# A change to a kernel

A Trainium2 kernel in raw Bass. Each change is traced through the code before it is run; then its result is given, and at the end why.

## The inputs

From the reference program:

~~~python
kernel_name = 'mk_early_fusion_d1_tok_img512_r4_0fade8'
~~~

The reference program's inputs, by name, type and shape:

~~~text
x: float32 [64, 3, 224, 224]
txt: float32 [64, 77, 128]
L0_tok_conv_w: float32 [768, 128]
L0_tok_conv_b: float32 [128]
L0_tok_cls_token: float32 [1, 1, 128]
L0_tok_pos_embed: float32 [1, 197, 128]
L0_tok_ln1_w: float32 [4, 128]
L0_tok_ln1_b: float32 [4, 128]
L0_tok_qkv_w: float32 [4, 128, 384]
L0_tok_qkv_b: float32 [4, 384]
L0_tok_proj_w: float32 [4, 128, 128]
L0_tok_proj_b: float32 [4, 128]
L0_tok_ln2_w: float32 [4, 128]
L0_tok_ln2_b: float32 [4, 128]
L0_tok_fc1_w: float32 [4, 128, 256]
L0_tok_fc1_b: float32 [4, 256]
L0_tok_fc2_w: float32 [4, 256, 128]
L0_tok_fc2_b: float32 [4, 128]
L0_tok_norm_w: float32 [128]
L0_tok_norm_b: float32 [128]
L0_attn_q_w: float32 [128, 128]
L0_attn_kv_w: float32 [256, 128]
L0_ffn_ln_g: float32 [128]
L0_ffn_ln_b: float32 [128]
L0_ffn_w_r: float32 [8, 128]
L0_ffn_b_r: float32 [8]
L0_ffn_W1: float32 [8, 128, 512]
L0_ffn_b1: float32 [8, 512]
L0_ffn_W2: float32 [8, 512, 128]
L0_ffn_b2: float32 [8, 128]
~~~

## The kernel

This version passes the check below. Parts that the changes do not touch are left out, as marked.

~~~python
from contextlib import ExitStack
import concourse.bass as bass
# ... lines 3 to 8 stand in the diff
P = 128
BATCH = 64
HALF = BATCH // 2
DEPTH = 4
DIM = 128
HEADS = 8
HD = DIM // HEADS
# ... lines 16 to 19 left out
NPATCH = GRID * GRID
NTOK = NPATCH + 1
TXT = 77
EXPERTS = 8
# ... lines 24 to 26 left out
NVIT = 2 * RT
NALL = TXT + NVIT
ROWS = (TXT, RT, RT)
PIX = PATCH // 2
# ... lines 31 to 36 stand in the diff
G_ALL = G_EXP + 6
LEAD = 2
class Step:
    def __init__(self, i, u):
        if u >= SLOTS:
            i, u = i + 1, u - SLOTS
        elif u < 0:
            i, u = i - 1, u + SLOTS
        self.i, self.u = i, u
        self.n = i * SLOTS + u
        self.k = self.n if isinstance(i, int) else None
# ... lines 48 to 57 stand in the diff
            order.append(("T", n + LEAD))
        if n:
            order.append(("E0", n - 1))
        if n + LEAD < BATCH:
# ... lines 62 to 82 stand in the diff
        self.cross = cross
        self.tiles = ([(0, TXT, TXT, 0), (1, RT, RT, TXT), (2, RT, RT - 1, TXT + RT)] if cross
                      else [(1, RT, RT, 0), (2, RT, RT - 1, RT)])
        self.nq = NALL if cross else NVIT
        self.nk = self.nq - 1
        self.hpu = 1 if cross else 2
        self.upt = HEADS // self.hpu
# ... lines 90 to 102 stand in the diff
        self.exp_ready = sem(tag + "exp_ready")
        self.pv_done = sem(tag + "pv_done")
        self.out_ready = sem(tag + "out_ready")
        self.link = sem(tag + "link")
        self.bias_added = sem(tag + "bias_added")
    def kv(self, s):
        return s.at(1 if s.u % 2 == 0 else -1) if self.cross else s
    def last_kv(self, s):
        return s.at(1) if self.cross and s.u % 2 == 0 else s
def fusion_kernel(nc, d, out):
    with ExitStack() as ctx:
        def sb(name, shape, dt=F32):
            return ctx.enter_context(nc.sbuf_tensor(name, shape, dt))
        def sem(name):
# ... lines 117 to 132 stand in the diff
        wfc1 = sb("wfc1", [P, HID])
        wfc2 = sb("wfc2", [P, 2, DIM])
        vec_a = sb("vec_a", [P, 5])
# ... lines 136 to 139 left out
        qbias = sb("qbias", [P, 1])
        wx = sb("wx", [P, 3 * DIM])
        norm_rows = sb("norm_rows", [P, 2, DIM])
        vec_f = sb("vec_f", [P, 2 + EXPERTS * 4])
        w_r = sb("w_r", [P, EXPERTS])
        b_r = sb("b_r", [P, EXPERTS])
        br2 = sb("br2", [P, 2 * EXPERTS])
# ... lines 147 to 162 stand in the diff
        probs = sb("probs", [P, 4, 2 * NVIT])
        oT = sb("oT", [P, 2, NALL])
        rec = sb("rec", [P, 2, HEADS])
        on = sb("on", [P, 2 * DIM])
        onT = sb("onT", [P, NVIT])
        gT = att[:, 0:4 * NVIT].rearrange("p (s c n) -> p s c n", s=2, c=2)
        bn = sb("bn", [P, 3, 6])
        ag = sb("ag", [P, 3, 2])
# ... lines 171 to 178 stand in the diff
        ga = att[:, 2 * NG:3 * NG]
        gb = att[:, 3 * NG:4 * NG]
# ... lines 181 to 187 stand in the diff
        outp = [ctx.enter_context(nc.psum_tensor(f"outp{i}", [P, 512], F32)) for i in range(2)]
        const_in = sem("const_in")
# ... lines 190 to 192 left out
        conv_done = sem("conv_done")
        conv_taken = sem("conv_taken")
        emb_done = sem("emb_done")
        emb_link = sem("emb_link")
# ... lines 197 to 238 left out
        X = Attention(True, sem)
        def h_tile(b, t, rows=None):
# ... lines 241 to 250 left out
        block = ctx.enter_context(nc.Block())
        @block.sync
        def _(sp):
            def const(dst, src):
                sp.dma_start(dst, src).then_inc(const_in, 16)
# ... lines 256 to 262 stand in the diff
                    const(wconv[half * SHIFT:half * SHIFT + CROWS, :, :], d["conv_w"][half])
                const(on[0:RT, 0:DIM], d["pos"][0:RT, :])
                const(on[0:RT - 1, DIM:2 * DIM], d["pos"][RT:NTOK, :])
                const(probs[1:RT, 0, 0:DIM], d["conv_b"].partition_broadcast(RT - 1))
# ... lines 267 to 292 left out
            def load_attention(l):
                sp.dma_start(wqkv[:, :], d["qkv_w"][bass.ds(l, 1)].rearrange("o k n -> (o k) n")).then_inc(wa_in, 16)
                sp.dma_start(wproj[:, :], d["proj_w"][bass.ds(l, 1)].rearrange("o k n -> (o k) n")).then_inc(wa_in, 16)
                sp.dma_start(vec_a[:, :], d["vec"][bass.ds(l, 1), :, 0:5].rearrange("o k n -> (o k) n")).then_inc(wa_in, 16)
                sp.dma_start(row_a[0:RT, :], d["rows"][bass.ds(l * 2, 1), :].broadcast_to([RT, DIM])).then_inc(wa_in, 16)
            def load_mlp(l):
                sp.dma_start(wfc1[:, :], d["fc1_w"][bass.ds(l, 1)].rearrange("o k n -> (o k) n")).then_inc(wm_in, 16)
                sp.dma_start(wfc2[:, :, :], d["fc2_w"][bass.ds(l, 1)].rearrange("o (c k) n -> (o k) c n", c=2)).then_inc(wm_in, 16)
                sp.dma_start(vec_m[:, :], d["vec"][bass.ds(l, 1), :, 5:VBIAS].rearrange("o k n -> (o k) n")).then_inc(wm_in, 16)
                sp.dma_start(row_m[0:RT, :], d["rows"][bass.ds(l * 2 + 1, 1), :].broadcast_to([RT, DIM])).then_inc(wm_in, 16)
            with nc.allow_non_contiguous_dma(reason="small rows of constants"):
                load_attention(0)
                load_mlp(0)
                with sp.Fori(1, DEPTH) as l:
                    sp.wait_ge(A.link, l * (A.tail * BATCH))
# ... lines 308 to 314 stand in the diff
                sp.wait_ge(e_acc, b * EXPERTS + (EXPERTS + 2))
                for t, lo, rows in ((0, NTOK, TXT), (1, 0, RT), (2, RT, RT - 1)):
                    sp.dma_start(out[bass.ds(b, 1), lo:lo + rows, :].rearrange("o p n -> (o p) n"),
                                 h_tile(b, t, rows)).then_inc(out_done, 16)
            sp.wait_ge(out_done, 16 * 3 * BATCH)
        @block.tensor
        def _(pe):
            pe.wait_ge(const_in, 16 * CONSTS)
            pe.wait_ge(setup_v, 2)
            def conv(b, u, first):
# ... lines 325 to 328 left out
                for q in range(PIX):
                    mm = pe.matmul(misc[u][:, 0:NPATCH], wconv[0:SHIFT + CROWS, q, :],
                                   img[0:SHIFT + CROWS, :, :, q], start=(q == 0), stop=(q == PIX - 1))
                mm.then_inc(conv_done, 1)
            def embed(b, u, first):
                pe.wait_ge(conv_taken, b + 1)
                if not first:
                    pe.wait_ge(emb_link, b * 7 - 13)
                for t in range(2):
                    mm = pe.transpose(plain[u][0:RT, t * DIM:(t + 1) * DIM],
                                      eT[:, u, t * RT:(t + 1) * RT], ident[:, :])
                mm.then_inc(emb_done, 1)
# ... lines 341 to 347 left out
                embed(i * 2, 0, False)
                embed(i * 2 + 1, 1, False)
# ... lines 350 to 357 stand in the diff
                            mm = pe.transpose(misc[bank][:, col:col + rows], xn[0:rows, s.u % 2, t, :],
                                              ident[0:rows, 0:rows])
                    elif name == "V":
                        for t, (_, rows, _, col) in enumerate(T.tiles):
                            mm = pe.matmul(misc[bank][0:rows, t * DIM:(t + 1) * DIM], y[:, col:col + rows], wv,
# ... lines 363 to 389 stand in the diff
                    mm = pe.transpose(low[:, t * P:t * P + rows], negm[0:rows, s.u % 2, t, :],
                                      identb[0:rows, 0:rows])
# ... lines 392 to 415 stand in the diff
                rows = T.tiles[t][2]
                for j in range(T.hpu):
                    hd = (w % T.upt) * T.hpu + j
                    lo = GROUP * (hd % 4)
                    mm = pe.matmul(outp[hd // 4][lo:lo + GROUP, 0:T.nq], vaug[0:rows, T.kv(s).u, t, hd, :],
                                   probs[0:rows, w % 4, j * T.nq:(j + 1) * T.nq],
# ... lines 422 to 429 stand in the diff
                    for c in range(2):
                        mm = pe.transpose(misc[bank][0:rows, (2 * k + c) * P:(2 * k + c + 1) * P],
                                          oT[:, c, col:col + rows], ident[:, :])
                mm.then_inc(T.job_done[bank], 1)
            def end_job(T, s, base, j):
                name = f"E{j}"
                if T.cross:
                    back(T, s, base, [j], name)
                    return
# ... lines 439 to 448 stand in the diff
                                          ident[0:RT, 0:RT])
                    else:
                        mm = pe.matmul(misc[bank][0:RT, t * DIM:(t + 1) * DIM], onT[:, t * RT:(t + 1) * RT],
                                       wproj[:, :], start=True, stop=True)
                mm.then_inc(T.job_done[bank], 1)
            def attention(T, base, w_all):
# ... lines 455 to 460 stand in the diff
                def step(s):
                    ahead = s.k is None or s.k + LEAD < BATCH
                    more = s.k is None or s.k + 1 < BATCH
                    for w in range(T.units):
# ... lines 465 to 468 left out
                        if w == 2 and ahead:
                            project(T, s.at(LEAD), base, "QKV", wq, wk, wv)
                        if w == 3 and s.k != 0:
# ... lines 472 to 477 stand in the diff
                        if more:
                            for x in T.slots[w]:
# ... lines 480 to 591 left out
            def experts(n, more):
                pe.wait_ge(e_y, n + 1)
                for e in range(EXPERTS):
# ... lines 595 to 603 left out
                    if e == 2:
                        pe.wait_ge(e_gs, n + 1)
                        for t, (_, rows, _, col) in enumerate(X.tiles):
                            mm = pe.matmul(misc[1][0:rows, t * DIM:(t + 1) * DIM], gateT[0:EXPERTS, col:col + rows],
# ... lines 608 to 620 left out
        def _(act):
            act.wait_ge(const_in, 16 * CONSTS)
            act.wait_ge(setup_v, 2)
            with act.Fori(0, HALF) as i:
                for u in range(2):
                    act.wait_ge(conv_done, i * 2 + (u + 1))
                    act.activation(eT[:, u, 1:1 + NPATCH], misc[u][:, 0:NPATCH], ACT.Copy).then_inc(conv_taken, 1)
            def deviation(src):
# ... lines 629 to 636 stand in the diff
                y = yT[:, s.u % 2, 0:T.nq]
                if T.cross:
                    act.activation(y, ps[:, 0:T.nq], ACT.Copy).then_inc(taken, 1)
# ... lines 640 to 656 stand in the diff
                first = 0
                if T.cross:
                    act.activation(vaug[0:TXT, s.u, 0, :, 0:HD], v[0:TXT, 0], ACT.Copy)
                    first = 1
                act.activation(vaug[0:RT, s.u, first:first + 2, :, 0:HD], v[0:RT, first:first + 2],
                               ACT.Copy).then_inc(taken, 1)
            def take_max(T, s, base):
                ps, taken = take(T, s, base, "M")
                low = ps[:, :].bitcast(BF16)
                first, col = 0, 0
                if T.cross:
                    act.activation(mT[:, s.u % 2, 0:TXT], low[:, 0:TXT], ACT.Copy)
                    first, col = 1, TXT
                act.activation(mT[:, s.u % 2, col:col + 2 * RT].rearrange("p (t n) -> p t n", t=2),
                               low[:, first * P:(first + 2) * P].rearrange("p (t n) -> p t n", t=2)[:, :, 0:RT],
                               ACT.Copy).then_inc(taken, 1)
            def take_output(T, s, base):
                act.wait_ge(T.pv_done, (base * BATCH + (s.n + 1)) * T.units)
                for c in range(2):
                    ins = act.activation(oT[:, c, 0:T.nq], outp[c][:, 0:T.nq], ACT.Copy)
                ins.then_inc(T.out_ready, 1)
            def exp_unit(T, s, base, w):
                act.wait_ge(T.score_ready, (base * BATCH + s.n) * T.units + (w + 1))
                if not (s.k == 0 and w < 4):
                    act.wait_ge(T.pv_done, (base * BATCH + s.n) * T.units + (w - 3))
                rows = T.tiles[w // T.upt][2]
                act.activation(probs[0:rows, w % 4, 0:T.hpu * T.nq], score[w % 2][0:rows, 0:T.hpu * T.nq],
                               ACT.Exp).then_inc(T.exp_ready, 1)
# ... lines 685 to 692 stand in the diff
                    for w in range(T.units):
# ... lines 694 to 703 stand in the diff
                    take_output(T, s, base)
                def take_heads(T, s, base):
                    ps, taken = take(T, s, base, "E1")
                    act.activation(onT[:, :], ps[:, 0:NVIT], ACT.Copy).then_inc(taken, 1)
# ... lines 708 to 716 left out
            def mlp(l):
                def norm(n, u):
                    act.wait_ge(m_t, l * BATCH + n + 1)
                    act.activation(yT[:, u, 0:NVIT], misc[u][:, 0:NVIT], ACT.Identity, bias=vec_m[:, 1:2],
                                   scale=vec_m[:, 0:1]).then_inc(m_y, 1)
                def gelu(n, u):
                    act.wait_ge(m_f1, l * BATCH + n + 1)
                    for c in range(2):
                        ins = act.activation(gT[:, u, c, :], plain[u][:, c * NVIT:(c + 1) * NVIT], ACT.Gelu,
# ... lines 726 to 766 left out
            def expert_gelus(n):
                for e in range(EXPERTS):
                    for c in range(4):
                        act.wait_ge(e_f1, n * 32 + (4 * e + c + 1))
                        act.activation(hidT[:, e % 2, c, :], plain[c % 2][:, 0:NALL], ACT.Gelu,
                                       bias=vec_f[:, 2 + 4 * e + c:3 + 4 * e + c]).then_inc(e_g, 1)
# ... lines 773 to 779 left out
        def _(dve):
# ... lines 781 to 788 left out
            dve.memset(gateT[:, :], 0.0).then_inc(e_g, 1)
            dve.memset(rec[:, :, :], 0.0).then_inc(e_acc, 1)
            dve.memset(bn[:, :, :], 0.0).then_inc(e_acc, 1)
            for T in (A, X):
                for free in (*T.job_taken, T.out_ready):
# ... lines 794 to 799 stand in the diff
                              ALU.add).then_inc(setup_v, 1)
            dve.wait_ge(setup_v, 2)
            dve.wait_ge(txt_in, 16)
            def stats(b, tiles, link, v):
                dve.sem_inc(passed_v, 1)
                for t in tiles:
                    ins = dve.bn_stats(bn[0:ROWS[t], t, :], h_tile(b, t))
                ins.then_inc(link, 1)
                dve.wait_ge(link, v + 1)
                dve.sem_inc(passed_v, 1)
                for t in tiles:
                    ins = dve.bn_aggr(ag[0:ROWS[t], t, :], bn[0:ROWS[t], t, :])
                ins.then_inc(link, 1)
                dve.wait_ge(link, v + 2)
# ... lines 814 to 816 left out
            with dve.Fori(0, HALF) as i:
                for u in range(2):
                    b = i * 2 + u
                    dve.wait_ge(emb_done, b + 1)
                    dve.tensor_tensor(h_image(b), plain[u][0:RT, 0:2 * DIM],
                                      posb[0:RT, :, :].rearrange("p t n -> p (t n)"), ALU.add).then_inc(emb_link, 1)
                    dve.wait_ge(emb_link, b * 7 + 1)
                    stats(b, [1, 2], emb_link, b * 7 + 1)
                    stats(b, [0], emb_link, b * 7 + 4)
            def invert(count):
                dve.wait_ge(sd_ready, count)
                dve.reciprocal(rs[0:RT, :], sd[0:RT, :]).then_inc(rs_ready, 1)
                dve.wait_ge(rs_ready, count)
            def normalise(b, slot, tiles, scale):
                for k, t in enumerate(tiles):
                    ins = dve.tensor_scalar(xn[0:ROWS[t], slot, k, :], h_tile(b, t), mean(b, t), stat(scale, b, t),
# ... lines 833 to 862 stand in the diff
                rows = T.tiles[t][1]
                h0 = (w % T.upt) * T.hpu
                src = plain[w % 2][0:rows, :].rearrange("p (j n) -> p j n", j=2)[:, :, 0:T.nk] if T.hpu == 2 \
# ... lines 866 to 868 left out
            def end_image(T, s, base):
                ps, taken, _ = take(T, s, base, "E0")
                v = base * (T.tail * BATCH) + s.n * T.tail
                o = ps[0:RT, 0:512].rearrange("p (t h x) -> p t h x", t=2, h=HEADS)
                dve.reciprocal(rec[0:RT, :, :].unsqueeze(3), o[:, :, :, HD:HD + 1]).then_inc(T.link, 1)
                dve.wait_ge(T.link, v + 1)
# ... lines 875 to 877 left out
            def end_projected(T, s, base):
                ps, taken, count = take(T, s, base, "E2")
# ... lines 880 to 884 left out
            def end_cross(T, s, base, j):
                ps, taken, count = take(T, s, base, f"E{j}")
                v = s.n * T.tail + 5 * j
                t, rows, _, _ = T.tiles[j]
                o = ps[0:rows, 0:256].rearrange("p (h x) -> p h x", h=HEADS)
                dve.reciprocal(rec[0:rows, 0, :].unsqueeze(2), o[:, :, HD:HD + 1]).then_inc(T.link, 1)
                dve.wait_ge(T.link, v + 1)
                dve.tensor_tensor(on[0:rows, 0:DIM].rearrange("p (d h) -> p h d", h=HEADS), o[:, :, 0:HD],
                                  rec[0:rows, 0, :].unsqueeze(2).to_broadcast([rows, HEADS, HD]),
                                  ALU.mult).then_inc(taken, 1)
                dve.wait_ge(taken, count)
                b = s.sample
                dve.tensor_tensor(h_tile(b, t), h_tile(b, t), on[0:rows, 0:DIM], ALU.add).then_inc(T.link, 1)
                dve.wait_ge(T.link, v + 2)
                stats(b, [t], T.link, v + 2)
            def attention(T, base):
# ... lines 901 to 908 stand in the diff
                def step(s):
                    inner = s.k is None
                    for w in range(T.units):
                        if w == 1 and s.k != 0:
                            if T.cross:
# ... lines 914 to 926 stand in the diff
                            else:
# ... lines 928 to 933 stand in the diff
                for u in range(SLOTS):
                    step(Step(0, u))
                with dve.Fori(1, BATCH // SLOTS - 1) as i:
# ... lines 937 to 947 left out
            def mlp(l):
# ... lines 949 to 952 left out
                def residual(n, u):
# ... lines 954 to 956 left out
                    dve.tensor_tensor(h_image(n), score[u][0:RT, 0:2 * DIM], h_image(n), ALU.add).then_inc(m_link, 1)
# ... lines 958 to 964 left out
                        norm(i * 2 + (u + 3), (u + 1) % 2)
                        residual(i * 2 + u, u)
# ... lines 967 to 972 stand in the diff
                dve.tensor_scalar(qbias[:, :], vec_a[:, 2:3], float(HD) ** -0.5, None, ALU.mult).then_inc(fold_v, 1)
                dve.wait_ge(fold_pe, l + 1)
                dve.tensor_tensor(row_a[0:RT, :], plain[0][0:RT, 0:DIM], row_a[0:RT, :], ALU.add).then_inc(fold_done, 1)
# ... lines 976 to 980 left out
            def final_norm(n):
                for t in (1, 2):
                    ins = dve.tensor_scalar(h_tile(n, t), h_tile(n, t), mean(n, t), stat(rs, n, t),
                                            ALU.subtract, ALU.mult)
                ins.then_inc(n_xn, 1)
# ... lines 986 to 1067 left out
            def experts(n, more):
# ... lines 1069 to 1083 left out
                for e in range(EXPERTS):
# ... lines 1085 to 1087 left out
                    dve.wait_ge(e_f2, n * EXPERTS + (e + 1))
                    dve.wait_ge(e_acc, n * EXPERTS + (e + 2))
                    for t in range(3):
                        ins = dve.scalar_tensor_tensor(
# ... lines 1092 to 1094 left out
                    ins.then_inc(e_acc, 1)
            expert_rows(0)
            with dve.Fori(0, BATCH - 1) as b:
                experts(b, True)
            experts(BATCH - 1, False)
# ... lines 1100 to 1114 stand in the diff
                return pool.tensor_tensor(image, image, row.unsqueeze(1).to_broadcast([RT, 2, DIM]), ALU.add)
            def add_output_bias(T, s, base):
                if T.cross:
                    return
# ... lines 1119 to 1131 stand in the diff
                with pool.Fori(1, BATCH // SLOTS - 1) as i:
                    for u in range(SLOTS):
                        step(Step(i, u))
# ... lines 1135 to 1144 left out
            with pool.Fori(0, BATCH) as b:
# ... lines 1146 to 1149 left out
                pool.tensor_tensor(image, image, norm_rows[0:RT, 0, :].unsqueeze(1).to_broadcast(wide),
                                   ALU.mult).then_inc(n_w, 1)
                pool.wait_ge(n_w, b + 1)
                pool.sem_inc(passed_p, 1)
                pool.tensor_tensor(image, image, norm_rows[0:RT, 1, :].unsqueeze(1).to_broadcast(wide),
                                   ALU.add).then_inc(n_h, 1)
            attention(X, 0)
def kernel(**inputs):
# ... lines 1158 to 1160 left out
    a = {k: np.asarray(v) for k, v in inputs.items()}
    t = {k[len("L0_tok_"):]: v for k, v in a.items() if k.startswith("L0_tok_")}
    f = {k[len("L0_ffn_"):]: v for k, v in a.items() if k.startswith("L0_ffn_")}
# ... lines 1164 to 1170 stand in the diff
        "conv_w": conv,
        "conv_b": t["conv_b"],
        "cls": t["cls_token"].reshape(1, DIM),
# ... lines 1174 to 1185 left out
        "b_r": f["b_r"],
        "w1": f["W1"],
# ... lines 1188 to 1194 stand in the diff
    }
    nc = bacc.Bacc("TRN2", target_bir_lowering=False, num_devices=1)
# ... lines 1197 to 1205 left out
~~~

## The check

Each version is built for the chip and then run in the instruction-level simulator with its race detector on. The run must end, and the outputs must be finite and agree with the reference within bounds. A version can fail by a data race, a semaphore race, a deadlock, NaN or inf, wrong values, a read of memory that it has not written, or a refusal by the build. The simulator fills memory that was never written with NaN and refuses most reads of bytes that still belong to an earlier tile. The race detector takes semaphore waits and drains, with what follows from them, as order. Queue order serves between TensorE's matmuls and transposes, except in the row-tile case below; on another engine it does not order a compute instruction's write after an earlier compute instruction's read, whatever the distance. It also counts as data races, when nothing orders them, two engines on one PSUM bank and 32-partition quadrant, reads included; two matmuls from different row tiles of one tiling mode into one bank and quadrant; and two Pool instructions in which different Q7 cores both read or both write the same 16 partitions, the cores being counted from each operand's start partition. A wait on an engine's compute instruction covers its earlier compute instructions. Most reads of SBUF or PSUM bytes last written under another tensor's name are refused, padding included.

## Change 1, to the kernel above

~~~diff
--- before.py
+++ after.py
@@ -3,6 +3,7 @@
 from concourse import mybir
 F32 = mybir.dt.float32
 BF16 = mybir.dt.bfloat16
+F16 = mybir.dt.float16
 ALU = mybir.AluOpType
 ACT = mybir.ActivationFunctionType
 AX = mybir.AxisListType
@@ -31,6 +32,9 @@
 CROWS = 3 * PATCH
 SHIFT = 64
 GROUP = 32
+PAIRS = HEADS // 2
+PART = 64
+NPAD = 276
 VBIAS = 9
 SLOTS = 4
 G_EXP = 19
@@ -48,10 +52,10 @@
         self.sample = i * (SLOTS // 2) + (u // 2 + HALF * (u % 2))
     def at(self, d):
         return Step(self.i, self.u + d)
-def job_order():
+def job_order(spread):
     order = []
     for m in range(LEAD):
-        order += [("T", m), ("Q", m), ("K", m), ("V", m)]
+        order += [(name, m) for name in ("T", "Q", "K", "V", *spread)]
     order.append(("M", 0))
     for n in range(BATCH):
         if n + LEAD < BATCH:
@@ -62,21 +66,19 @@
             order += [("Q", n + LEAD), ("K", n + LEAD), ("V", n + LEAD)]
         if n:
             order += [("E1", n - 1), ("E2", n - 1)]
+        if n + LEAD < BATCH:
+            order += [(name, n + LEAD) for name in spread]
         if n + 1 < BATCH:
             order.append(("M", n + 1))
-    order += [("E0", BATCH - 1), ("E1", BATCH - 1), ("E2", BATCH - 1)]
-    return order
-JOBS = {job: at for at, job in enumerate(job_order())}
-PER_STEP = 8
-PHASE_JOBS = len(JOBS) // 2
+    return order + [("E0", BATCH - 1), ("E1", BATCH - 1), ("E2", BATCH - 1)]
 INNER = 5
-def bank_of(name, s):
+def bank_of(T, name, s):
     if s.k is not None:
-        at = JOBS[(name, s.k)]
+        at = T.jobs[(name, s.k)]
         return at % 2, at // 2
     k = INNER + (s.u - INNER) % SLOTS + SLOTS
-    at = JOBS[(name, k)]
-    return at % 2, s.n * (PER_STEP // 2) + (at // 2 - k * PER_STEP // 2)
+    at = T.jobs[(name, k)]
+    return at % 2, s.n * (T.per_step // 2) + (at // 2 - k * T.per_step // 2)
 class Attention:
     def __init__(self, cross, sem):
         tag = "x_" if cross else "a_"
@@ -90,13 +92,19 @@
         self.units = len(self.tiles) * self.upt
         self.slots = ([[] for _ in range(4)] + [[2 * w, 2 * w + 1] for w in range(4)]
                       + [[8 + w] for w in range(16)] if cross else [[w] for w in range(self.units)])
+        self.cpj = 1 if cross else 2
+        self.spread = [f"{side}{c}" for side in "kq" for c in range(PAIRS // self.cpj)]
+        self.spread_at = {w + 6: [name] for w, name in enumerate(self.spread)} if cross \
+            else {6: self.spread[:2], 7: self.spread[2:]}
+        self.jobs = {job: at for at, job in enumerate(job_order(self.spread))}
+        self.per_step = 8 + len(self.spread)
+        self.phase_jobs = len(self.jobs) // 2
         self.tail = 15 if cross else 4
         self.xn_ready = sem(tag + "xn_ready")
         self.job_done = [sem(tag + f"job_done{i}") for i in range(2)]
         self.job_taken = [sem(tag + f"job_taken{i}") for i in range(2)]
-        self.keys_ready = sem(tag + "keys_ready")
-        self.qlow_ready = sem(tag + "qlow_ready")
-        self.qhead_ready = sem(tag + "qhead_ready")
+        self.hi_ready = sem(tag + "hi_ready")
+        self.lo_ready = sem(tag + "lo_ready")
         self.plain_ready = sem(tag + "plain_ready")
         self.max_taken = sem(tag + "max_taken")
         self.score_ready = sem(tag + "score_ready")
@@ -117,16 +125,18 @@
             return ctx.enter_context(nc.semaphore(name))
         h = sb("h", [P, BATCH * 3 * DIM])
         big = sb("big", [P, 2 * EXPERTS * EHID])
+        words = SLOTS * HEADS * NPAD // 2
+        qst_words = big[:, 0:words]
+        qst = qst_words.bitcast(F16).rearrange("p (s h n) -> p s h n", s=SLOTS, h=HEADS)
+        kst = big[:, words:words * 3 // 2].bitcast(F16).rearrange("p (s c n) -> p s c n", s=SLOTS, c=PAIRS)
+        qk = big[:, words * 3 // 2:words * 3 // 2 + 4 * NALL].rearrange("p (s k n) -> p s k n", s=2, k=2)
         imgs = [big[:, s * GRID * IMG:(s + 1) * GRID * IMG] for s in range(2)]
         w1 = big[:, 0:EXPERTS * EHID].rearrange("p (e f) -> p e f", e=EXPERTS)
         w2 = big[:, EXPERTS * EHID:2 * EXPERTS * EHID].rearrange("p (e c n) -> p e c n", e=EXPERTS, c=4)
-        att = sb("att", [P, 3 * HEADS * NALL])
-        NQH = HEADS * NALL
-        qhead = [att[:, s * NQH:(s + 1) * NQH] for s in range(2)]
-        qlow_all = att[:, 2 * NQH:3 * NQH].bitcast(BF16)
-        qlow = [qlow_all[:, s * NQH:(s + 1) * NQH] for s in range(2)]
+        att = sb("att", [P, 4 * BATCH * 3 * EXPERTS])
         wconv = att[:, 0:PIX * DIM].rearrange("p (q n) -> p q n", q=PIX)
         posb = att[:, PIX * DIM:PIX * DIM + 2 * DIM].rearrange("p (t n) -> p t n", t=2)
+        parts32 = att[:, 2048:2048 + 16 * P]
         eT = att[:, PIX * DIM + 2 * DIM:PIX * DIM + 2 * DIM + 2 * NVIT].rearrange("p (s n) -> p s n", s=2)
         wqkv = sb("wqkv", [P, 3 * DIM])
         wproj = sb("wproj", [P, DIM])
@@ -147,16 +157,14 @@
         b2 = sb("b2", [P, DIM])
         ident = sb("ident", [P, P])
         identb = sb("identb", [P, P], BF16)
-        mask = sb("mask", [P, HEADS])
+        parts = sb("parts", [P, 2, 2, PAIRS, P], F16)
+        hilo = sb("hilo", [P, 2, 2, 2, NPAD], F16)
         rank = sb("rank", [P, EXPERTS])
         sel32 = sb("sel32", [P, HEADS])
         sel = sb("sel", [P, HEADS, RT], BF16)
         eps = sb("eps", [P, 1])
         xn = sb("xn", [P, 2, 3, DIM])
         yT = sb("yT", [P, 2, NALL])
-        qt = sb("qt", [P, 2, NALL])
-        k32 = sb("k32", [P, SLOTS, NALL])
-        klow = sb("klow", [P, SLOTS, NALL + 1], BF16)
         vaug = sb("vaug", [P, SLOTS, 3, HEADS, GROUP])
         negm = sb("negm", [P, 2, 3, P], BF16)
         mT = sb("mT", [P, 2, NALL + 1], BF16)
@@ -171,8 +179,9 @@
         mv = sb("mv", [P, BATCH * 6])
         sd = sb("sd", [P, BATCH * 3])
         rs = sb("rs", [P, BATCH * 3])
-        keys = k32[:, :, :].rearrange("p s n -> p (s n)")
-        rr, s1, s2 = (keys[:, k * BATCH * 3:(k + 1) * BATCH * 3] for k in range(3))
+        rr = sb("rr", [P, BATCH * 3])
+        s1 = sb("s1", [P, BATCH * 3])
+        s2 = sb("s2", [P, BATCH * 3])
         NG = BATCH * 3 * EXPERTS
         logit = att[:, 0:NG]
         gate = att[:, NG:2 * NG]
@@ -181,7 +190,7 @@
         hidT = att[:, 2 * NG:2 * NG + 8 * NALL].rearrange("p (s c n) -> p s c n", s=2, c=4)
         top = probs[:, :, :].rearrange("p s n -> p (s n)")[:, 0:6 * BATCH * 3].rearrange("p (k n) -> p k n", k=6)
         gnow = sb("gnow", [P, 3 * EXPERTS])
-        gateT = qt[0:EXPERTS, 0, :]
+        gateT = oT[0:EXPERTS, 0, :]
         misc = [ctx.enter_context(nc.psum_tensor(f"misc{i}", [P, 512], F32)) for i in range(2)]
         plain = [ctx.enter_context(nc.psum_tensor(f"plain{i}", [P, 512], F32)) for i in range(2)]
         score = [ctx.enter_context(nc.psum_tensor(f"score{i}", [P, 512], F32)) for i in range(2)]
@@ -256,7 +265,7 @@
             sp.wait_ge(setup_v, 1)
             with nc.allow_non_contiguous_dma(reason="small rows of constants"):
                 const(ident[:, :], d["c_ident"])
-                const(mask[:, :], d["c_mask"])
+                const(parts32, d["c_parts"])
                 const(rank[:, :], d["c_rank"].partition_broadcast(P))
                 const(sel32[:, :], d["c_sel"])
                 for half in range(2):
@@ -308,7 +317,7 @@
                     load_attention(l)
                     sp.wait_ge(m_link, l * (4 * BATCH))
                     load_mlp(l)
-            sp.wait_ge(conv_done, BATCH)
+            sp.wait_ge(X.link, X.tail * BATCH)
             sp.dma_start(w1, d["w1"].rearrange("e k f -> k e f")).then_inc(moe_in, 16)
             sp.dma_start(w2, d["w2"].rearrange("e (c k) n -> k e c n", c=4)).then_inc(moe_in, 16)
             with sp.Fori(0, BATCH) as b:
@@ -350,8 +359,8 @@
             def project(T, s, base, names, wq, wk, wv):
                 y = yT[:, s.u % 2, :]
                 for name in names:
-                    bank, at = bank_of(name, s)
-                    pe.wait_ge(T.job_taken[bank], base * PHASE_JOBS + (at + 1))
+                    bank, at = bank_of(T, name, s)
+                    pe.wait_ge(T.job_taken[bank], base * T.phase_jobs + (at + 1))
                     if name == "T":
                         pe.wait_ge(T.xn_ready, base * BATCH + s.n + 1)
                         for t, (_, rows, _, col) in enumerate(T.tiles):
@@ -363,27 +372,40 @@
                                            start=True, stop=True)
                     else:
                         if name == "Q":
-                            tbank, tat = bank_of("T", s)
-                            pe.wait_ge(T.job_taken[tbank], base * PHASE_JOBS + (tat + 2))
+                            tbank, tat = bank_of(T, "T", s)
+                            pe.wait_ge(T.job_taken[tbank], base * T.phase_jobs + (tat + 2))
                         mm = pe.matmul(misc[bank][:, 0:T.nq], wq if name == "Q" else wk, y[:, 0:T.nq],
                                        start=True, stop=True)
                     mm.then_inc(T.job_done[bank], 1)
+            def spread(T, s, base, name):
+                bank, at = bank_of(T, name, s)
+                pe.wait_ge(T.job_taken[bank], base * T.phase_jobs + (at + 1))
+                pe.wait_ge(T.lo_ready, base * BATCH + s.n + 1)
+                side = "qk".index(name[0])
+                for j in range(T.cpj):
+                    for part in range(2):
+                        mm = pe.matmul(misc[bank][:, j * T.nq:(j + 1) * T.nq],
+                                       parts[:, side, part, int(name[1]) * T.cpj + j, :],
+                                       hilo[:, s.u % 2, part, side, 0:T.nq], start=(part == 0), stop=(part == 1))
+                mm.then_inc(T.job_done[bank], 1)
+            def spread_taken(T, s, base):
+                for side, owner in (("q", s), ("k", T.last_kv(s))):
+                    bank, at = bank_of(T, f"{side}{PAIRS // T.cpj - 1}", owner)
+                    pe.wait_ge(T.job_taken[bank], base * T.phase_jobs + (at + 2))
             def plain_unit(T, s, base, w):
                 if w == 0:
-                    pe.wait_ge(T.qlow_ready, base * BATCH + s.n + 1)
-                    pe.wait_ge(T.keys_ready, base * BATCH + T.last_kv(s).n + 1)
+                    spread_taken(T, s, base)
                 if not (s.k == 0 and w < 2):
                     pe.wait_ge(T.max_taken, (base * BATCH + s.n) * T.units + (w - 1))
                 _, rows, _, col = T.tiles[w // T.upt]
-                q = qlow[s.u % 2][:, 0:HEADS * T.nq].rearrange("p (h n) -> p h n", h=HEADS)
-                keys = klow[:, T.kv(s).u, 0:T.nk]
                 for j in range(T.hpu):
-                    mm = pe.matmul(plain[w % 2][0:rows, j * 256:j * 256 + T.nk],
-                                   q[:, (w % T.upt) * T.hpu + j, col:col + rows], keys, start=True, stop=True)
+                    hd = (w % T.upt) * T.hpu + j
+                    mm = pe.matmul(plain[w % 2][0:rows, j * 256:j * 256 + T.nk], qst[:, s.u, hd, col:col + rows],
+                                   kst[:, T.kv(s).u, hd // 2, 0:T.nk], start=True, stop=True)
                 mm.then_inc(T.plain_ready, 1)
             def max_job(T, s, base):
-                bank, at = bank_of("M", s)
-                pe.wait_ge(T.job_taken[bank], base * PHASE_JOBS + (at + 1))
+                bank, at = bank_of(T, "M", s)
+                pe.wait_ge(T.job_taken[bank], base * T.phase_jobs + (at + 1))
                 pe.wait_ge(T.max_taken, (base * BATCH + s.n + 1) * T.units)
                 low = misc[bank][:, :].bitcast(BF16)
                 for t, (_, rows, _, col) in enumerate(T.tiles):
@@ -392,24 +414,23 @@
                 mm.then_inc(T.job_done[bank], 1)
             def score_unit(T, s, base, w):
                 if w == 0:
-                    pe.wait_ge(T.qhead_ready, base * BATCH + s.n + 1)
-                    pe.wait_ge(T.keys_ready, base * BATCH + T.last_kv(s).n + 1)
-                    bank, at = bank_of("M", s)
-                    pe.wait_ge(T.job_taken[bank], base * PHASE_JOBS + (at + 2))
+                    spread_taken(T, s, base)
+                    bank, at = bank_of(T, "M", s)
+                    pe.wait_ge(T.job_taken[bank], base * T.phase_jobs + (at + 2))
                 if not (s.k == 0 and w < 2):
                     pe.wait_ge(T.exp_ready, (base * BATCH + s.n) * T.units + (w - 1))
                 _, _, rows, col = T.tiles[w // T.upt]
                 h0 = (w % T.upt) * T.hpu
-                pe.matmul(score[w % 2][0:rows, 0:T.hpu * T.nq], k32[:, T.kv(s).u, col:col + rows],
-                          qhead[s.u % 2][:, h0 * T.nq:(h0 + T.hpu) * T.nq], start=True, stop=False)
+                pe.matmul(score[w % 2][0:rows, 0:T.hpu * T.nq], kst[:, T.kv(s).u, h0 // 2, col:col + rows],
+                          qst[:, s.u, h0:h0 + T.hpu, 0:T.nq], start=True, stop=False)
                 for j in range(T.hpu):
                     mm = pe.matmul(score[w % 2][0:rows, j * T.nq:(j + 1) * T.nq], sel[:, h0 + j, 0:rows],
                                    mT[:, s.u % 2, 0:T.nq], start=False, stop=(j == T.hpu - 1))
                 mm.then_inc(T.score_ready, 1)
             def value_unit(T, s, base, w):
                 if w == 0:
-                    bank, at = bank_of("V", T.kv(s))
-                    pe.wait_ge(T.job_taken[bank], base * PHASE_JOBS + (at + 2))
+                    bank, at = bank_of(T, "V", T.kv(s))
+                    pe.wait_ge(T.job_taken[bank], base * T.phase_jobs + (at + 2))
                     pe.wait_ge(T.out_ready, base * BATCH + (s.n + 1))
                 pe.wait_ge(T.exp_ready, (base * BATCH + s.n) * T.units + (w + 1))
                 t = w // T.upt
@@ -422,8 +443,8 @@
                                    start=(t == 0), stop=(t == len(T.tiles) - 1), tile_position=(0, lo))
                 mm.then_inc(T.pv_done, 1)
             def back(T, s, base, tiles, name):
-                bank, at = bank_of(name, s)
-                pe.wait_ge(T.job_taken[bank], base * PHASE_JOBS + (at + 1))
+                bank, at = bank_of(T, name, s)
+                pe.wait_ge(T.job_taken[bank], base * T.phase_jobs + (at + 1))
                 pe.wait_ge(T.out_ready, base * BATCH + (s.n + 2))
                 for k, t in enumerate(tiles):
                     _, rows, _, col = T.tiles[t]
@@ -439,10 +460,10 @@
                 if j == 0:
                     back(T, s, base, [0, 1], name)
                     return
-                bank, at = bank_of(name, s)
-                pe.wait_ge(T.job_taken[bank], base * PHASE_JOBS + (at + 1))
-                pbank, pat = bank_of(f"E{j - 1}", s)
-                pe.wait_ge(T.job_taken[pbank], base * PHASE_JOBS + (pat + 2))
+                bank, at = bank_of(T, name, s)
+                pe.wait_ge(T.job_taken[bank], base * T.phase_jobs + (at + 1))
+                pbank, pat = bank_of(T, f"E{j - 1}", s)
+                pe.wait_ge(T.job_taken[pbank], base * T.phase_jobs + (pat + 2))
                 for t in range(2):
                     if j == 1:
                         mm = pe.transpose(misc[bank][:, t * RT:(t + 1) * RT], on[0:RT, t * DIM:(t + 1) * DIM],
@@ -455,6 +476,8 @@
                 wq, wk, wv = (w_all[:, k * DIM:(k + 1) * DIM] for k in range(3))
                 for m in range(LEAD):
                     project(T, Step(0, m), base, "TQKV", wq, wk, wv)
+                    for name in T.spread:
+                        spread(T, Step(0, m), base, name)
                 for w in range(T.units):
                     plain_unit(T, Step(0, 0), base, w)
                 max_job(T, Step(0, 0), base)
@@ -472,6 +495,9 @@
                             end_job(T, s.at(-1), base, 1)
                         if w == 5 and s.k != 0:
                             end_job(T, s.at(-1), base, 2)
+                        if ahead:
+                            for name in T.spread_at.get(w, ()):
+                                spread(T, s.at(LEAD), base, name)
                         score_unit(T, s, base, w)
                         if w >= 2:
                             value_unit(T, s, base, w - 2)
@@ -629,8 +655,8 @@
                 act.activation(sd[0:RT, :], src, ACT.Sqrt, bias=eps[0:RT, :]).then_inc(sd_ready, 1)
             variances = mv[0:RT, :].rearrange("p (n s) -> p n s", s=2)[:, :, 1]
             def take(T, s, base, name):
-                bank, at = bank_of(name, s)
-                act.wait_ge(T.job_done[bank], base * PHASE_JOBS + (at + 1))
+                bank, at = bank_of(T, name, s)
+                act.wait_ge(T.job_done[bank], base * T.phase_jobs + (at + 1))
                 return misc[bank], T.job_taken[bank]
             def take_turned(T, s, base):
                 ps, taken = take(T, s, base, "T")
@@ -640,17 +666,26 @@
                 else:
                     act.activation(y, ps[:, 0:T.nq], ACT.Identity, bias=vec_a[:, 1:2],
                                    scale=vec_a[:, 0:1]).then_inc(taken, 1)
-            def take_query(T, s, base, used):
+            def take_projection(T, s, base, used):
                 if used:
-                    act.wait_ge(T.qhead_ready, base * BATCH + s.n - 1)
-                    act.wait_ge(T.qlow_ready, base * BATCH + s.n - 1)
-                ps, taken = take(T, s, base, "Q")
-                q = qt[:, s.u % 2, 0:T.nq]
-                if T.cross:
-                    act.activation(q, ps[:, 0:T.nq], ACT.Copy, scale=float(DIM) ** -0.5).then_inc(taken, 1)
-                else:
-                    act.activation(q, ps[:, 0:T.nq], ACT.Identity, bias=qbias[:, :],
-                                   scale=float(HD) ** -0.5).then_inc(taken, 1)
+                    act.wait_ge(T.lo_ready, base * BATCH + s.n - 1)
+                for k, name in enumerate("QK"):
+                    ps, taken = take(T, s, base, name)
+                    dst = qk[:, s.u % 2, k, 0:T.nq]
+                    if T.cross:
+                        ins = act.activation(dst, ps[:, 0:T.nq], ACT.Copy, scale=1.0 if k else float(DIM) ** -0.5)
+                    elif k:
+                        ins = act.activation(dst, ps[:, 0:T.nq], ACT.Identity, bias=vec_a[:, 3:4])
+                    else:
+                        ins = act.activation(dst, ps[:, 0:T.nq], ACT.Identity, bias=qbias[:, :],
+                                             scale=float(HD) ** -0.5)
+                    ins.then_inc(taken, 1)
+            def take_keys(T, s, base, name):
+                ps, taken = take(T, s, base, name)
+                c = int(name[1]) * T.cpj
+                act.activation(kst[:, s.u, c:c + T.cpj, 0:T.nq],
+                               ps[:, 0:T.cpj * T.nq].rearrange("p (c n) -> p c n", c=T.cpj),
+                               ACT.Copy).then_inc(taken, 1)
             def take_value(T, s, base):
                 ps, taken = take(T, s, base, "V")
                 v = ps[:, 0:len(T.tiles) * DIM].rearrange("p (t h d) -> p t h d", t=len(T.tiles), h=HEADS)
@@ -685,8 +720,11 @@
             def attention(T, base):
                 for m in range(LEAD):
                     take_turned(T, Step(0, m), base)
-                    take_query(T, Step(0, m), base, False)
+                    take_projection(T, Step(0, m), base, False)
                     take_value(T, Step(0, m), base)
+                    for name in T.spread:
+                        if name[0] == "k":
+                            take_keys(T, Step(0, m), base, name)
                 take_max(T, Step(0, 0), base)
                 def step(s):
                     ahead = s.k is None or s.k + LEAD < BATCH
@@ -694,10 +732,14 @@
                         if w == 0 and ahead:
                             take_turned(T, s.at(LEAD), base)
                         if w == 2 and ahead:
-                            take_query(T, s.at(LEAD), base, True)
+                            take_projection(T, s.at(LEAD), base, True)
                             take_value(T, s.at(LEAD), base)
                         if w == 3 and s.k != 0 and not T.cross:
                             take_heads(T, s.at(-1), base)
+                        if ahead:
+                            for name in T.spread_at.get(w, ()):
+                                if name[0] == "k":
+                                    take_keys(T, s.at(LEAD), base, name)
                         exp_unit(T, s, base, w)
                     if s.k is None or s.k + 1 < BATCH:
                         take_max(T, s.at(1), base)
@@ -794,6 +836,7 @@
                     dve.sem_inc(free, 1)
             dve.wait_ge(const_in, 16 * CONSTS)
             dve.tensor_copy(identb[:, :], ident[:, :])
+            dve.tensor_copy(parts[:, :, :, :, :].rearrange("p a b c n -> p (a b c n)"), parts32)
             dve.tensor_copy(sel[:, :, :], sel32[:, :].unsqueeze(2).to_broadcast([P, HEADS, RT]))
             dve.tensor_tensor(posb[0:RT, :, :], on[0:RT, :].rearrange("p (t n) -> p t n", t=2),
                               probs[0:RT, 0, 0:2 * DIM].rearrange("p (t n) -> p t n", t=2),
@@ -833,30 +876,27 @@
                                             ALU.subtract, ALU.mult)
                 return ins
             def take(T, s, base, name):
-                bank, at = bank_of(name, s)
-                dve.wait_ge(T.job_done[bank], base * PHASE_JOBS + (at + 1))
-                return misc[bank], T.job_taken[bank], base * PHASE_JOBS + (at + 2)
+                bank, at = bank_of(T, name, s)
+                dve.wait_ge(T.job_done[bank], base * T.phase_jobs + (at + 1))
+                return misc[bank], T.job_taken[bank], base * T.phase_jobs + (at + 2)
             def norm_rows_of(T, s, base, wait):
                 if wait:
-                    bank, at = bank_of("T", s.at(-2))
-                    dve.wait_ge(T.job_done[bank], base * PHASE_JOBS + (at + 1))
+                    bank, at = bank_of(T, "T", s.at(-2))
+                    dve.wait_ge(T.job_done[bank], base * T.phase_jobs + (at + 1))
                 normalise(s.sample, s.u % 2, [t[0] for t in T.tiles], rs).then_inc(T.xn_ready, 1)
-            def take_keys(T, s, base):
-                ps, taken, count = take(T, s, base, "K")
-                if T.cross:
-                    dve.tensor_copy(k32[:, s.u, 0:T.nq], ps[:, 0:T.nq]).then_inc(taken, 1)
-                else:
-                    dve.tensor_scalar(k32[:, s.u, 0:T.nq], ps[:, 0:T.nq], vec_a[:, 3:4], None,
-                                      ALU.add).then_inc(taken, 1)
-                dve.wait_ge(taken, count)
-                dve.tensor_copy(klow[:, s.u, 0:T.nq], k32[:, s.u, 0:T.nq]).then_inc(T.keys_ready, 1)
-            def low_queries(T, s, base):
-                bank, at = bank_of("Q", s)
-                dve.wait_ge(T.job_taken[bank], base * PHASE_JOBS + (at + 2))
-                shape = [P, HEADS, T.nq]
-                dve.tensor_tensor(qlow[s.u % 2][:, 0:HEADS * T.nq].rearrange("p (h n) -> p h n", h=HEADS),
-                                  qt[:, s.u % 2, 0:T.nq].unsqueeze(1).to_broadcast(shape),
-                                  mask[:, :].unsqueeze(2).to_broadcast(shape), ALU.mult).then_inc(T.qlow_ready, 1)
+            def high_part(T, s, base):
+                _, _, count = take(T, s, base, "K")
+                bank, _ = bank_of(T, "K", s)
+                dve.wait_ge(T.job_taken[bank], count)
+                dve.tensor_copy(hilo[:, s.u % 2, 0, :, 0:T.nq], qk[:, s.u % 2, :, 0:T.nq]).then_inc(T.hi_ready, 1)
+            def take_queries(T, s, base, name):
+                ps, taken, _ = take(T, s, base, name)
+                block = ps[:, 0:T.cpj * T.nq].rearrange("p (c n) -> p c n", c=T.cpj)
+                for half in range(2):
+                    h0 = 2 * int(name[1]) * T.cpj + half
+                    ins = dve.tensor_copy(qst[half * PART:(half + 1) * PART, s.u, h0:h0 + 2 * T.cpj - 1:2, 0:T.nq],
+                                          block[half * PART:(half + 1) * PART, :, :])
+                ins.then_inc(taken, 1)
             def max_unit(T, s, base, w):
                 dve.wait_ge(T.plain_ready, (base * BATCH + s.n) * T.units + (w + 1))
                 t = w // T.upt
@@ -901,8 +941,10 @@
                 for m in range(LEAD):
                     norm_rows_of(T, Step(0, m), base, False)
                 for m in range(LEAD):
-                    take_keys(T, Step(0, m), base)
-                    low_queries(T, Step(0, m), base)
+                    high_part(T, Step(0, m), base)
+                    for name in T.spread:
+                        if name[0] == "q":
+                            take_queries(T, Step(0, m), base, name)
                 norm_rows_of(T, Step(0, LEAD), base, True)
                 for w in range(T.units):
                     max_unit(T, Step(0, 0), base, w)
@@ -914,13 +956,11 @@
                                 end_cross(T, s.at(-1), base, 0)
                             else:
                                 end_image(T, s.at(-1), base)
-                        if w == 2 and (inner or s.k + LEAD < BATCH):
-                            take_keys(T, s.at(LEAD), base)
                         if w == 3:
                             if T.cross and s.k != 0:
                                 end_cross(T, s.at(-1), base, 1)
                             if inner or s.k + LEAD < BATCH:
-                                low_queries(T, s.at(LEAD), base)
+                                high_part(T, s.at(LEAD), base)
                         if w == 5 and s.k != 0:
                             if T.cross:
                                 end_cross(T, s.at(-1), base, 2)
@@ -928,6 +968,10 @@
                                 end_projected(T, s.at(-1), base)
                         if w == 6 and (inner or s.k + LEAD + 1 < BATCH):
                             norm_rows_of(T, s.at(LEAD + 1), base, True)
+                        if inner or s.k + LEAD < BATCH:
+                            for name in T.spread_at.get(w, ()):
+                                if name[0] == "q":
+                                    take_queries(T, s.at(LEAD), base, name)
                         if inner or s.k + 1 < BATCH:
                             for x in T.slots[w]:
                                 max_unit(T, s.at(1), base, x)
@@ -967,6 +1011,8 @@
                 norm(BATCH - 1, 1)
                 for n in range(BATCH - 4, BATCH):
                     residual(n, n % 2)
+            dve.wait_ge(emb_link, 7 * BATCH)
+            dve.memset(qst_words, 0.0)
             with dve.Fori(0, DEPTH) as l:
                 dve.wait_ge(wa_in, l * (16 * WA) + 16 * WA)
                 dve.tensor_scalar(row_v[:, :], ident[:, :], 0.0, vec_a[:, 4:5], ALU.mult, ALU.add)
@@ -1100,15 +1146,10 @@
         @block.gpsimd
         def _(pool):
             pool.wait_ge(const_in, 16 * CONSTS)
-            def head_queries(T, s, base):
-                if s.k is None or s.k > 1:
-                    pool.wait_ge(T.score_ready, (base * BATCH + s.n - 1) * T.units)
-                bank, at = bank_of("Q", s)
-                pool.wait_ge(T.job_taken[bank], base * PHASE_JOBS + (at + 2))
-                shape = [P, HEADS, T.nq]
-                pool.tensor_tensor(qhead[s.u % 2][:, 0:HEADS * T.nq].rearrange("p (h n) -> p h n", h=HEADS),
-                                   qt[:, s.u % 2, 0:T.nq].unsqueeze(1).to_broadcast(shape),
-                                   mask[:, :].unsqueeze(2).to_broadcast(shape), ALU.mult).then_inc(T.qhead_ready, 1)
+            def low_part(T, s, base):
+                pool.wait_ge(T.hi_ready, base * BATCH + s.n + 1)
+                pool.tensor_tensor(hilo[:, s.u % 2, 1, :, 0:T.nq], qk[:, s.u % 2, :, 0:T.nq],
+                                   hilo[:, s.u % 2, 0, :, 0:T.nq], ALU.subtract).then_inc(T.lo_ready, 1)
             def add_bias(b, row):
                 pool.sem_inc(passed_p, 1)
                 image = h_image(b).rearrange("p (t n) -> p t n", t=2)
@@ -1119,13 +1160,12 @@
                 pool.wait_ge(T.xn_ready, base * BATCH + s.n + 1)
                 add_bias(s.sample, row_a[0:RT, :]).then_inc(T.bias_added, 1)
             def attention(T, base):
-                head_queries(T, Step(0, 0), base)
                 for m in range(LEAD):
+                    low_part(T, Step(0, m), base)
                     add_output_bias(T, Step(0, m), base)
                 def step(s):
-                    if s.k is None or s.k + 1 < BATCH:
-                        head_queries(T, s.at(1), base)
                     if s.k is None or s.k + LEAD < BATCH:
+                        low_part(T, s.at(LEAD), base)
                         add_output_bias(T, s.at(LEAD), base)
                 for u in range(SLOTS):
                     step(Step(0, u))
@@ -1164,7 +1204,14 @@
     cols = [t["ln1_w"], t["ln1_b"]] + [t["qkv_b"][:, k * DIM:(k + 1) * DIM] for k in range(3)]
     cols += [t["ln2_w"], t["ln2_b"], t["fc1_b"][:, 0:DIM], t["fc1_b"][:, DIM:HID]]
     conv = t["conv_w"].reshape(CROWS, 2, PIX, DIM).transpose(1, 0, 2, 3)
-    head = (np.arange(P)[:, None] // HD == np.arange(HEADS)[None]).astype(np.float32)
+    row = np.arange(P)
+    feature = (row // PART) * HD + row % HD
+    piece = row % PART // HD
+    parts = np.zeros((P, 2, 2, PAIRS, P), np.float32)
+    for side, wanted in enumerate((piece % 2, piece // 2)):
+        for part in range(2):
+            for pair in range(PAIRS):
+                parts[pair * 2 * HD + feature, side, part, pair, row] = wanted == part
     laid = {
         "x": a["x"].reshape(BATCH * 3, GRID, PATCH, IMG).transpose(0, 2, 1, 3),
         "txt": a["txt"],
@@ -1188,7 +1235,7 @@
         "w2": f["W2"],
         "b2": f["b2"],
         "c_ident": np.eye(P, dtype=np.float32),
-        "c_mask": head,
+        "c_parts": parts.reshape(P, 16 * P),
         "c_sel": (np.arange(P)[:, None] == np.arange(HEADS)[None]).astype(np.float32),
         "c_rank": np.arange(EXPERTS, 0, -1).astype(np.float32),
         "c_eps": np.full((P, 1), EPS, np.float32),
~~~

### Trace

1. The hunks in order.
- Constants: `F16`, `PAIRS`=4, `PART`=64, `NPAD`=276.
- `job_order(spread)` and `bank_of(T, ...)`: spread jobs join the two `misc` banks; `per_step` and `phase_jobs` become per phase.
- `Attention`: `cpj`, `spread`, `spread_at`, `hi_ready`, `lo_ready`; `slots` stays as context.
- Buffers: `qst`, `kst`, `qk` in `big`; `att` resized; `parts32`, `parts`, `hilo` added; `qt`, `k32`, `klow`, `mask` gone; `rr`, `s1`, `s2` separate; `gateT` now in `oT`.
- SP: loads `c_parts`; the `w1` load waits on `X.link`.
- PE: `spread`, `spread_taken`, new operands in `plain_unit` and `score_unit`, and the calls by `spread_at`.
- ACT: `take_projection`, `take_keys`. DVE: `high_part`, `take_queries`, copy to `parts`, memset of `qst_words`. Pool: `low_part`. Host: `parts`.

2. Sizes. TXT=77, and NPAD=276 fits NALL=275, so RT=99 and NVIT=198. That agrees with a 14x14 grid: NPATCH=196 and NTOK=197=99+98. EHID=512 follows from the four 128-wide chunks. `big` holds 8192 words. `words`=4*8*276/2=4416; `kst` takes 4416 to 6624, which is 4416 halves =4*4*276; `qk` ends at 6624+1100=7724. All fits. `att` is 6144 words: `gb` ends at 4*1536=6144, `hidT` at 3072+2200=5272, `parts32` at 4096, and `eT` ends at 1676 below it.

3. Space. Added bytes: `parts` 4096, `hilo` 4416, three statistics 2304, in all 10816. Removed: 2200+4400+2208+32+1824=10664. Growth is 152 bytes. The full total has left-out lines (136 to 139), but the printed tensors come to about 209,600 bytes, and four small rows more stay under the roughly 208 KiB that the Trainium skill's SBUF page leaves after the descriptor scratch. No fault is visible here.

4. Algebra of the split. Row r of `parts` has half r//64 and piece r%64//16. q takes `piece % 2` (hi,lo,hi,lo) and k takes `piece // 2` (hi,hi,lo,lo), so a 64-row product sums all four hi/lo products for one head. `pair*2*HD+feature` reaches head 2*pair+half. `take_queries` writes partitions 0 to 63 of head 2c and 64 to 127 of head 2c+1; the other half must be zero. The slice `h0:h0+2*cpj-1:2` gives one head for cpj=1, and h0 and h0+2 for cpj=2. Values agree with the old masked product.

5. Are the zero halves written before the first read, and after the images are finished with? `dve.wait_ge(emb_link, 7 * BATCH)` comes after every `embed`, which waits on `conv_taken`, which follows `conv_done`; thus all reads of `imgs` are over. The memset reaches PE through `hi_ready`, `lo_ready` and PE's wait on `lo_ready`. Both accesses go by the name `big`. This closes.

6. Are the hi/lo buffers reused safely? `high_part` waits for K's `job_taken`, and ACT's Q copy precedes its K copy, so that wait covers both. Before writing `hilo` for image n+2, DVE has waited in `take_queries` on the last q job of image n, which follows all that image's spread matmuls and `low_part`. ACT waits `lo_ready >= base*64+s.n-1`, meaning that `low_part(n)` is complete, before rewriting `qk`. Closed.

7. PSUM in `spread`: for A, two groups of 198 columns, 396 in all, share a bank. The second `start` clears bits only, and the first group has ended by then; the Trainium skill's PSUM page says data stays. Operands are f16 by f16 with fp32 output, which is legal. `take_queries` reads partitions 64 to 127 of PSUM and writes the same partitions.

8. Job order for A. L=4, so `per_step`=12, even, and the bank of a name is constant from image 3 up to the last steps. PE's order per step is T, E0, Q K V at w=2, E1, E2 at w=5, k0 k1 at w=6, q0 q1 at w=7, M. `job_order` gives the same order. `phase_jobs`=64*12/2=384. In A, `last_kv(s)` is s, and the plain units of s+1 start at w=0 of step s, using spread jobs of step s-1 (or the prologue). All of A's waits can be met.

9. Phase X. L=8, `per_step`=16, units=24. `slots` has four empty lists, then [0,1] at w=4, [2,3] at w=5, and so on. `spread_at` is `{w + 6: [name]}`: k0..k3 at w=6..9, q0..q3 at w=10..13. The suspicion: are the keys that a plain unit needs already spread when PE reaches it?

10. Step 0 of X. At w=4 PE runs the plain units of image 1. Image 1 has odd u, so `last_kv` returns image 1 itself, spread in the prologue. The wait is met. Image 0's prologue plain units need image 1, also spread there.

11. Step 1 of X. At w=4 the list `[0, 1]` calls for units 0 and 1 of `s.at(1)`, image 2. The body under PE's `for x in T.slots[w]:` is left out, but DVE's matching loop shows `max_unit(T, s.at(1), base, x)`. For image 2, u is even, and `return s.at(1) if self.cross and s.u % 2 == 0 else s` names image 3. `spread_taken` then waits for job k3 of image 3. That job is issued by `spread(T, s.at(LEAD), base, name)` in this same step 1, but at w=9, later in PE's stream.

12. Numbers. Prologue jobs are 0 to 23, M0 is 24, step 0 is 25 to 37. Step 1: T 38, E0 39, Q 40, K 41, V 42, E1 43, E2 44, k0..k3 45 to 48. k3 is at 48, bank 0, at//2=24, so the wait is `job_taken[0] >= 26`. The initial increment gives 1. By w=4 PE has issued even jobs up to 42 at most, 22 jobs, so the semaphore can reach 23. Jobs 44, 46 and 48 are missing, and they stand behind this wait on PE.

13. Could another engine supply the increments? Every `job_taken` increment after setup follows a `job_done` from PE. PE's wait stands in its own stream, and later matmuls are not issued past it. ACT, DVE and Pool then starve in turn. The removed `keys_ready` wait had needed only K of image 3, projected at w=2 of step 1, before w=4; the new jobs at w=6 to 9 moved the keys behind their first use.

14. Remaining places. The `w1` load waits `X.link >= 15*64`; the three `end_cross` calls give 5 each, so 960 would be right, had X ended. `gateT` in `oT` loses its setup zeros to `take_output`; its writer is left out, and it comes after the stall anyway.

15. Weighing. Phase A runs through on the printed lines with no race found. Phase X stops at image 1's step, w=4, on every schedule, since the wait and its supplier are on the same queue in the wrong order. The forecast is a deadlock.

Verdict before the run: it deadlocks (chance of passing: 3 in 100).

### Result

The version deadlocked.

~~~text
DeadlockException: Deadlock detected!
simulate(): machine quiescent with 12 timeline(s) still parked — deadlock:
  Core 0: PE waits for ACT, ACT waits for PE.
  The program has branches, so an instruction said to be still to come may never run.
  Core 0: PE is stuck at I-3322 (EventSemaphore, just before kernel.py:403): x_job_taken0 (Sem168) is 23 and must be >= 26. ACT I-8072 (Activation, kernel.py:686) would add 1, but comes 5 instructions after I-8064, where ACT is stuck; 73 more instructions would add to it.
  Core 0: ACT is stuck at I-8064 (EventSemaphore, just before kernel.py:718): x_score_ready (Sem174) is 29 and must be >= 30. PE I-3332 (Matmult, kernel.py:427) would add 1, but comes 7 instructions after I-3322, where PE is stuck; 258 more instructions would add to it.
  Core 0: DVE is stuck at I-11816 (TensorReduce, kernel.py:907): x_plain_ready (S
~~~

## Trying a fix

Steps 11 to 13 found it: PE wants `x_job_taken0` at 26, job k3 of image 3, has 23, and issues k3 only at w=9; ACT waits for `x_score_ready` 30, score unit 5 of step 1, behind PE. The message breaks off inside DVE's line. The repair must start X's plain units after k3; `slots` orders PE and DVE alike.

~~~diff
--- before.py
+++ after.py
@@ -91,6 +91,6 @@
         self.upt = HEADS // self.hpu
         self.units = len(self.tiles) * self.upt
-        self.slots = ([[] for _ in range(4)] + [[2 * w, 2 * w + 1] for w in range(4)]
-                      + [[8 + w] for w in range(16)] if cross else [[w] for w in range(self.units)])
+        self.slots = ([[] for _ in range(9)] + [[2 * w, 2 * w + 1] for w in range(9)]
+                      + [[w] for w in range(18, 24)] if cross else [[w] for w in range(self.units)])
         self.cpj = 1 if cross else 2
         self.spread = [f"{side}{c}" for side in "kq" for c in range(PAIRS // self.cpj)]
~~~

The new table has 9 + 9 + 6 = 24 lists and names units 0 to 23 once. At w=9 PE issues k3 before unit 0, and ACT takes k3 before its exp unit 9. The q jobs at w=10 to 13 stand before the units on PE and DVE alike, so no new circle appears. Space is unchanged. The risk is a fault further on that the stall hid: the router's or experts' left-out lines with `gateT` now in `oT`. Chance of passing: 80 in 100.

The patched version passed the check.

The run confirms that phase X ends, and with it the race detector's and the reference's checks; nothing was run on a chip. The patch cures the fault: the keys now precede their first reader on PE. It gives up the plain units at w=4 to 8, and their overlap with the score units there, and doubles them up to w=17. The spread jobs stay as the change had them. No other printed place needs mending.

## Why change 1 failed

The rule comes from the code, and the message confirms it: a wait cannot be met by later instructions of its own engine. `self.spread_at` and `slots` are both tables over w, and the change moved the keys in one without moving their first reader in the other. The old kernel had the same `slots`; its `keys_ready` needed only K, projected at w=2. A chip would hang too; the Trainium skill's debugging page counts unsatisfiable waits among hang causes (not run).

The trace in hindsight. Steps 11 and 12 decided it. Step 3 is false in its total: "about 209,600 bytes"; the printed tensors add up to 210,220, still about 2,600 under the limit of about 212,800, so its conclusion holds if the rows left out are small. That the build took the kernel settles the space doubt. Step 11 took PE's loop body from DVE's matching one, since PE's is left out; the stall fits that reading. The first run left the rest of phase X untested; the patched version ran through it and passed, `gateT` in `oT` included.

To carry over. When a change inserts a new producer job between a projection and its readers on one in-order engine, place the last such job ahead of its first reader, counted by unit number, for the image that looks furthest ahead, here the even image whose keys belong to the next one.
